# A change to a kernel

A Trainium2 kernel in Tile. Each change is traced through the code before it is run; then its result is given, and at the end why.

## The inputs

From the reference program:

~~~python
kernel_name = 'mk_gnn_resnorm_d4_gnn_r16_839b92'
~~~

The reference program's inputs, by name, type and shape:

~~~text
x: float32 [6250, 256]
src: int32 [106250]
dst: int32 [106250]
edge_weight: float32 [106250]
L0_gnn_w_self: float32 [256, 256]
L0_gnn_w_neigh: float32 [256, 256]
L1_gnn_W1: float32 [3, 256, 256]
L1_gnn_b1: float32 [3, 256]
L1_gnn_W2: float32 [3, 256, 256]
L1_gnn_b2: float32 [3, 256]
L1_gnn_eps: float32 [3]
L1_gnn_gamma: float32 [3, 256]
L1_gnn_beta: float32 [3, 256]
L2_gnn_W_gc: float32 [256, 256]
L2_gnn_b_gc: float32 [256]
L2_gnn_W_res: float32 [256, 256]
L2_gnn_b_res: float32 [256]
L2_gnn_Wg: float32 [256, 64]
L2_gnn_bg: float32 [64]
L2_gnn_w1: float32 [64, 256, 512]
L2_gnn_b1: float32 [64, 512]
L2_gnn_w2: float32 [64, 512, 256]
L2_gnn_b2: float32 [64, 256]
L2_gnn_gamma: float32 [256]
L2_gnn_beta: float32 [256]
L3_gnn_weight: float32 [256, 256]
L3_gnn_learnable_diag: float32 [256]
L3_gnn_bias: float32 [256]
~~~

## The kernel

This version passes the check below. Parts that the changes do not touch are left out, as marked.

~~~python
from contextlib import ExitStack
import concourse.bass as bass
import concourse.tile as tile
from concourse import mybir
from concourse._compat import with_exitstack
F32 = mybir.dt.float32
F16 = mybir.dt.float16
BF = mybir.dt.bfloat16
U8 = mybir.dt.uint8
I32 = mybir.dt.int32
U32 = mybir.dt.uint32
AF = mybir.ActivationFunctionType
OP = mybir.AluOpType
PSUM = bass.MemoryType.PSUM
DRAM = bass.MemoryType.DRAM
N = 6250
NT = 49
NP = NT * 128
LAST = N - (NT - 1) * 128
E = 106250
EP = 125
EC = E // EP
COLS = (18, 19)
WMAX = COLS[-1] * 128
NET = (E + 127) // 128
D = 256
H = 512
NX = 64
CAP = 1024
WPK = 2 * H + 4 * D + 4 + D
# ... lines 31 to 36 stand in the diff
SPARSE3 = [b for b in range(NT) if b not in DENSE3]
NG = (NT + 5) // 6
HW = NG * 64
RUN = 80
RR = NT + 2
# ... lines 42 to 47 stand in the diff
XCP = 3
VM = 8
THREE = ((0, 0), (0, 1), (1, 0))
WN = 2 * H + 4 * D
WDVE = 512
MOST = (32, 64, 64, 64)
# ... lines 54 to 56 left out
SLOTS = NX * CAP
DUMP = SLOTS
DUMPB = SLOTS + 2 * NP
class Banks:
    def __init__(self, pool, same=None, **bufs):
        self.pool, self.same, self.bufs = pool, same or {}, bufs
    def tile(self, shape, dt, name):
        name = self.same.get(name, name)
        return self.pool.tile(shape, dt, name=name, bufs=self.bufs.get(name, 1))
@with_exitstack
def tile_gnn(ctx: ExitStack, tc: tile.TileContext, x, xT, src, dst, ew,
# ... lines 68 to 76 left out
        return pool.tile(shape, dt, name=name)
# ... lines 78 to 87 left out
    ADJ = dram("ADJ", [ND, 128, NT * 128], F16)
    AGG = dram("AGG", [NP + 128, D], F32)
    REC = dram("REC", [DUMPB + 512, 2], I32)
    YT = dram("YT", [2 * NP + 128, D], F32)
    RUNS = dram("RUNS", [RUN, NT, 2 * RR], F32)
    SRT = dram("SRT", [2 * NT * (WMAX + RUN) + 2 * RR * RUN, 1], F32)
    SP = [mybir.EngineType.SP]
    cp = ctx.enter_context(tc.tile_pool(name="consts", bufs=1))
# ... lines 96 to 104 left out
    nc.gpsimd.iota(iofi, pattern=[[1, 128]], base=0, channel_multiplier=0)
    iopi = cp.tile([128, 2], I32, name="iopi")
    nc.gpsimd.iota(iopi, pattern=[[128, 2]], base=0, channel_multiplier=1)
    iof = cp.tile([128, 128], F32, name="iof")
    nc.vector.tensor_copy(iof, iofi)
    iof16 = cp.tile([128, 128], F16, name="iof16")
    nc.gpsimd.iota(iof16, pattern=[[1, 128]], base=0, channel_multiplier=0, allow_small_or_imprecise_dtypes=True)
    iop = cp.tile([128, 2], F32, name="iop")
# ... lines 113 to 117 left out
    ident = cp.tile([128, 128], F32, name="ident")
    nc.vector.tensor_scalar(ident, iof, iop[:, 0:1], None, op0=OP.is_equal)
    below16 = cp.tile([128, 128], F16, name="below16")
    nc.vector.tensor_scalar(below16, iof, iop[:, 0:1], None, op0=OP.is_gt)
    epsc = cp.tile([128, 1], F32, name="epsc")
    nc.vector.memset(epsc, EPS)
    rowm = cp.tile([128, 1], F32, name="rowm")
    nc.vector.tensor_scalar(rowm, iop[:, 0:1], float(LAST), None, op0=OP.is_lt)
    onesl = cp.tile([128, 128], F32, name="onesl")
    nc.vector.tensor_scalar(onesl, ones, rowm, None, op0=OP.mult)
# ... lines 128 to 134 stand in the diff
    vals = cp.tile([128, NT, 2], F32, name="vals")
    acc = [cp.tile([128, NX], F16, name=f"acc{i}") for i in range(2)]
    bad2_i = cp.tile([1, 1], I32, name="bad2_i")
    over = cp.tile([128, NT], F32, name="over")
    zero16 = cp.tile([128, 2 * NT], F16, name="zero16")
    nc.vector.memset(zero16, 0.0)
    recv = cp.tile([128, 2, 2], I32, name="recv")
    nc.gpsimd.iota(recv, pattern=[[NP, 2], [0, 2]], base=0, channel_multiplier=1)
    nc.gpsimd.iota(recv[:, :, 0], pattern=[[0, 2]], base=0, channel_multiplier=1)
    with tc.tile_pool(name="prep", bufs=1) as pp, tc.tile_pool(name="prep_ps", bufs=1, space=PSUM) as pps:
        di = pp.tile([EP, EC + 1], I32, name="di")
# ... lines 146 to 166 left out
        wh = pp.tile([EP, 2], F32, name="wh")
# ... lines 168 to 170 left out
        nc.tensor.matmul(whp, has, wh, start=True, stop=True)
# ... lines 172 to 191 left out
    def layers(ctx, CT):
        W = CT * 128
        WS = W + RUN
        TBL = NT * WS
        ep = ctx.enter_context(tc.tile_pool(name="edges", bufs=1))
        edges = ep.tile([128, NT, CT], I32, name="edges")
        dloc = ep.tile([128, NT, CT], F32, name="dloc")
        wgt = ep.tile([128, NT, CT], F32, name="wgt")
        slo = ep.tile([128, NT, CT], F32, name="slo")
        hix = ep.tile([128, NT, CT], F16, name="hix")
        P = {}
# ... lines 203 to 205 left out
        gps = sctx.enter_context(tc.tile_pool(name="gps", bufs=1, space=PSUM))
        sop = sctx.enter_context(tc.tile_pool(name="sop", bufs=2))
# ... lines 208 to 214 left out
        def tile_sources(pool, b):
            hi = pool.tile([128, 7, CT], I32, name="hi", bufs=2)
            nc.vector.tensor_scalar(hi, edges[:, b:b + 7, :], 7, None, op0=OP.arith_shift_right)
            nc.vector.scalar_tensor_tensor(slo[:, b:b + 7, :], hi, -128.0, edges[:, b:b + 7, :], op0=OP.mult, op1=OP.add)
            no = pool.tile([128, 7, CT], F32, name="no", bufs=2)
            nc.vector.tensor_scalar(no, dloc[:, b:b + 7, :], 127.5, 1000.0, op0=OP.is_gt, op1=OP.mult)
            nc.vector.tensor_tensor(hix[:, b:b + 7, :], hi, no, OP.add)
        def edge_loads(pool):
            for b in range(NT):
                tile_edges(b)
                if b % 7 == 6:
# ... lines 226 to 288 stand in the diff
            nc.vector.tensor_scalar(m[:, 0:1], row, NT - 0.5, float(RUN), op0=OP.is_gt, op1=OP.mult)
            nc.vector.tensor_tensor(P["step"][:, 0:1], P["step"][:, 1:2], m[:, 0:1], OP.add)
            nc.vector.tensor_scalar(m[:, 0:1], row, NT + 0.5, float(RUN), op0=OP.is_gt, op1=OP.mult)
            nc.vector.tensor_tensor(P["step"][:, 0:1], P["step"][:, 0:1], m[:, 0:1], OP.add)
# ... lines 293 to 300 stand in the diff
            P["at"] = at
            P["left"] = sop.tile([128, CT, CT], F16, name="ru_l", bufs=1)
            nc.vector.tensor_tensor(P["left"], iof16[:, :CT, None].to_broadcast([128, CT, CT]),
                                    iof16[:, None, :CT].to_broadcast([128, CT, CT]), OP.is_gt)
        def sort_stream():
            S = {}
            def ranks1(b):
                S["ha"] = one_hot(sop, hix[:, b, :], NT, "ha", 1)
            def ranks2(b):
                S["pre"] = gps.tile([128, NT], F32, name="pre")
                for c in range(CT):
                    nc.tensor.matmul(S["pre"], below16, S["ha"][:, c, :], start=(c == 0), stop=(c == CT - 1))
# ... lines 313 to 326 left out
            def places(b):
                rk = S["rk"]
                t = sop.tile([128, 6, CT], F32, name="pl", bufs=1)
                rot, neg, m, half, sp, jp = (t[:, k, :] for k in range(6))
# ... lines 331 to 347 left out
            def hots(b, a, z):
                o = one_hot(sop, S["sp"][:, a:z], RR, "so", 1)
                sv = sop.tile([128, z - a, 2, RR], F32, name="sv", bufs=1)
                for k, v in enumerate((S["v1"], wgt[:, b, :])):
                    nc.vector.tensor_tensor(sv[:, :, k, :], o, v[:, a:z, None].to_broadcast([128, z - a, RR]), OP.mult)
                S["sv"] = sv
                S["jm"] = one_hot(sop, S["jp"][:, a:z], RUN, "jm", 1, F32, iof)
            def runs(b, a, z):
                if a == 0:
                    S["run"] = gps.tile([2 * RR, RUN], F32, name="pre")
# ... lines 358 to 368 left out
            def out1(b):
                at = P["at"]
# ... lines 371 to 378 left out
                ok = sop.tile([128, 2], F32, name="ok2", bufs=2)
                n = 2 * RR
                nc.vector.tensor_tensor(ok[:n, 0:1], at[:n, 0:1], at[:n, 1:2], OP.is_le)
                nc.vector.tensor_tensor(ok[:n, 1:2], at[:n, 0:1], P["dump"][:n], OP.subtract)
                nc.vector.tensor_tensor(ok[:n, 1:2], ok[:n, 1:2], ok[:n, 0:1], OP.mult)
                nc.vector.tensor_tensor(ok[:n, 1:2], ok[:n, 1:2], P["dump"][:n], OP.add)
                ix = sop.tile([128, 1], I32, name="rix", bufs=3)
                nc.vector.tensor_copy(ix[:n], ok[:n, 1:2])
                nc.gpsimd.indirect_dma_start(
                    out=SRT, out_offset=bass.IndirectOffsetOnAxis(ap=ix[:n], axis=0), in_=run, in_offset=None)
# ... lines 389 to 418 stand in the diff
            nc.vector.tensor_copy(bb[:, 0:1], bad_i)
            nc.vector.tensor_tensor(bb[:, 1:2], bb[:, 0:1], fp, OP.add)
            nc.vector.tensor_scalar(bb[:, 1:2], bb[:, 1:2], 1.0, None, op0=OP.min)
            nc.vector.tensor_copy(bad2_i, bb[:, 1:2])
        def scales(deg):
# ... lines 424 to 429 left out
        def degree_stream(ps):
# ... lines 431 to 433 left out
            for b in range(NT):
                a = one_hot(sop, hix[:, b, :], NT, "hh", 1)
                for k in range(2 if b in DENSE else 1):
                    for c0, c1 in ((0, 10), (10, CT)):
                        if k:
                            r = one_hot(sop, dloc[:, b, c0:c1], 128, "hr", 1)
                        else:
                            r = one_hot_act(sop, slo[:, b, c0:c1], "hr", 1)
                        yield
                        for c in range(c0, c1):
                            to, w = ((hist[:, 0, :], a[:, c, :]), (hist[:, 1, b:b + 1], ones16[:, 0:1]))[k]
                            nc.tensor.matmul(to, r[:, c - c0, :], w, start=False, stop=False, skip_group_check=True)
                        yield
            deg = sop.tile([128, 2, NT], F32, name="deg", bufs=1)
            nc.vector.tensor_copy(deg, hist)
            scales(deg)
            tot = ps.tile([128, NT], F32, name="g1")
            nc.tensor.matmul(tot, ones, deg[:, 0, :], start=True, stop=True)
# ... lines 452 to 464 stand in the diff
            for k in range(2):
                nc.tensor.transpose(pt[:, k, :], rows[:, k * 128:(k + 1) * 128], ident)
            t = wk.tile([128, 2, 128], F32, name=name)
            nc.scalar.activation(t, pt, AF.Copy)
            return t
        def product(ps, pairs, n=D, name="g2"):
            p = ps.tile([128, n], F32, name=name)
            m = [(a, w, k) for a, w in pairs for k in range(2)]
            for i, (a, w, k) in enumerate(m):
                nc.tensor.matmul(p, a[:, k, :], w[:, k, :], start=(i == 0), stop=(i == len(m) - 1))
            return p
        def stats(wk, t):
            st = wk.tile([128, 6], F32, name="st")
# ... lines 478 to 491 left out
        def load(wk, t, o, name, n=D):
# ... lines 493 to 495 left out
        def split(wk, v, b, par, table, scale=1.0):
            x = P["xs"][par][b]
            nc.scalar.activation(x[:, :D], v, AF.Copy)
            vs = wk.tile([128, D], F32, name="vs")
            nc.scalar.activation(vs, v, AF.Copy, scale=LO)
            nc.vector.scalar_tensor_tensor(x[:, D:], x[:, :D], -LO, vs, op0=OP.mult, op1=OP.add)
            nc.scalar.dma_start(rows(table, 128 * b), x)
        def pre0(wk, o):
            xr = load(wk, x, o, "xr")
            xt = wk.tile([128, 2, 128], F32, name="xt")
            cols = xT[:, o:o + 128] if isinstance(o, int) else xT[:, bass.ds(o, 128)]
            nc.sync.dma_start(xt, cols.rearrange("(k p) n -> p k n", p=128))
            return xr, xt
# ... lines 509 to 515 stand in the diff
            p = product(ps, [(xt, P["w0s"]), (at, P["w0n"])])
            sq = wk.tile([128, D], F32, name="vs")
            ss = wk.tile([128, 1], F32, name="ss")
            nc.scalar.activation(sq, p, AF.Square, accum_out=ss)
            nc.scalar.activation(ss, ss, AF.Sqrt)
            nc.vector.tensor_scalar(ss, ss, 1e-12, None, op0=OP.max)
# ... lines 522 to 540 left out
        def stage1(l, tout):
            def f(wk, ps, o, agg, pre):
# ... lines 543 to 550 left out
                zt = transposed(wk, ps, z, "at")
                yield
                p1 = ps.tile([128, 2, 128], F32, name="g1")
# ... lines 554 to 589 left out
        def stage2(wk, ps, o, agg, x2):
# ... lines 591 to 602 left out
            xg = P["xs"][0][o // 128].bitcast(F32) if isinstance(o, int) else wk.tile([128, D], F32, name="y")
# ... lines 604 to 618 left out
        def route(wk, ps, b, lg):
# ... lines 620 to 626 left out
            oh = wk.tile([128, NX], F16, name="oh")
# ... lines 628 to 631 left out
            pre = ps.tile([128, NX], F32, name="g1")
# ... lines 633 to 656 left out
            for k in range(2):
                st = nc.gpsimd.indirect_dma_start(
# ... lines 659 to 681 left out
        live = []
# ... lines 683 to 689 left out
        def gathers(wk, gp, ps, table, wgt, tiles, pre, stage, degrees=False):
            f16 = table.dtype == F16
            n = 2 * D if f16 else D
            for b in tiles:
                pr = pre(wk, 128 * b)
                agg = ps.tile([128, n], F32, name="agg")
                for c in range(CT):
                    g = gp.tile([128, n], table.dtype, name="g")
                    nc.gpsimd.indirect_dma_start(
                        out=g, out_offset=None, in_=table,
                        in_offset=bass.IndirectOffsetOnAxis(ap=edges[:, b, c:c + 1], axis=0))
                    s = gp.tile([128, 128], table.dtype, name="s", bufs=6)
                    io = iof16[:, :128] if f16 else iof
                    if wgt is not None:
                        nc.vector.tensor_scalar(s, io, dloc[:, b, c:c + 1], wgt[:, b, c:c + 1],
                                                op0=OP.is_equal, op1=OP.mult)
                    else:
                        nc.vector.tensor_scalar(s, io, dloc[:, b, c:c + 1], None, op0=OP.is_equal)
                    nc.tensor.matmul(agg, s, g, start=(c == 0), stop=(c == CT - 1))
                    if degrees:
                        nc.tensor.matmul(P["hist"][:, 1, b:b + 1], s, ones16[:, 0:1], start=False, stop=False,
                                         skip_group_check=True)
                    if c == CT - 1:
                        live.append(stage(wk, ps, 128 * b, agg, pr))
                    yield
        def products(wk, ap, ps, par, pre, stage):
            for j, b in enumerate(DENSE):
                pr = pre(wk, 128 * b)
                agg = ps.tile([128, 2 * D], F32, name="agg")
                for a in range(NT):
                    if a % 7 == 0:
                        m = ap.tile([128, 7, 128], F16, name="m")
                        nc.sync.dma_start(m.rearrange("p a d -> p (a d)"), ADJ[j, :, a * 128:(a + 7) * 128])
                    nc.tensor.matmul(agg, m[:, a % 7, :], P["xs"][par][a], start=(a == 0), stop=(a == NT - 1))
# ... lines 724 to 735 stand in the diff
                    o = k * RR
                    for t0, t1, r in ((0, s + 1, s), (s + 1, NT, s + NT)):
                        if t1 > t0:
                            a = t0 * n + r - t0 + o
                            nc.vector.tensor_copy(raw[:, k, t0:t1], rf[:, a:a + (t1 - t0 - 1) * (n - 1) + 1:n - 1])
                    nc.vector.tensor_copy(raw[:, k, NT:], rt[:, s, o + NT:o + RR])
                vi = bp.tile([RUN, RR], I32, name="vi", bufs=2)
                nc.vector.tensor_scalar(vi, raw[:, 0, :], -1.0, 0.0, op0=OP.add, op1=OP.max)
                hi = bp.tile([RUN, RR], I32, name="vh", bufs=2)
                nc.vector.tensor_scalar(hi, vi, 7, None, op0=OP.arith_shift_right)
                at = bp.tile([RUN, 2, RR], F32, name="vat", bufs=2)
                nc.vector.scalar_tensor_tensor(at[:, 0, :], hi, -128.0, vi, op0=OP.mult, op1=OP.add)
# ... lines 748 to 760 stand in the diff
                    z = RR
                m = z - a
                od = bp.tile([RUN, GB, 128], F16, name="od", bufs=3)
                oh = bp.tile([RUN, GB, 128], F16, name="oh", bufs=2)
                for o, q in ((od, 1), (oh, 0)):
                    nc.vector.tensor_tensor(o[:, :m, :], iof16[:RUN, None, :].to_broadcast([RUN, m, 128]),
                                            at[:, q, a:z, None].to_broadcast([RUN, m, 128]), OP.is_equal)
                ow = bp.tile([RUN, 2, GB, 128], F16, name="ow", bufs=3)
                nc.vector.tensor_tensor(ow[:, 0, :m, :], oh[:, :m, :], w2[:, 0, a:z, None].to_broadcast([RUN, m, 128]), OP.mult)
                for i in range(m):
                    nc.scalar.activation(ow[:, 1, i, :], oh[:, i, :], AF.Copy, scale=w2[:, 1, a + i:a + i + 1])
                return a, m, od, ow
            def build(a, m, od, ow):
                pa = ps.tile([128, GB, 128], F32, name="ab")
                for i in range(m):
                    j = min(i, NT - a)
                    for h in range(2):
                        nc.tensor.matmul(pa[:, j, :], od[:, i, :], ow[:, h, i, :], start=(i == j and h == 0),
                                         stop=(h == 1 and (i != NT - a or m == 1)))
                nb = min(m, NT + 1 - a)
                ab = bp.tile([128, GB, 128], F32, name="ab", bufs=3)
                nc.scalar.activation(ab[:, :nb, :], pa[:, :nb, :], AF.Copy)
                return a, nb, ab
            groups = [(s, k) for s in DENSE3 for k in range((NT + GB - 1) // GB)]
            cols, one, two = {}, [], []
            agg = None
            for g in range(len(groups) + 2):
# ... lines 788 to 792 left out
                if 1 <= g <= len(groups):
                    s, k, a, m, od, ow = one.pop(0)
                    two.append((s, k) + build(a, m, od, ow))
                if g >= 2:
                    s, k, a, nb, ab = two.pop(0)
                    if k == 0:
                        pr = pre(wk, 128 * s)
                        agg = ps.tile([128, D], F32, name="agg")
                    for i in range(nb):
                        t = a + i if a + i < NT else s
                        nc.tensor.matmul(agg, ab[:, i, :], P["xs"][0][t].bitcast(F32), start=(a + i == 0), stop=(a + i == NT))
# ... lines 804 to 810 stand in the diff
            got = bp.tile([128, 2, 5 * nd], F32, name="got", bufs=1)
# ... lines 812 to 817 stand in the diff
                nc.vector.tensor_scalar(gi, hi, 43.0, None, op0=OP.mult)
                nc.vector.tensor_scalar(gi, gi, 8, None, op0=OP.arith_shift_right)
                dg = bp.tile([128, CT], F32, name="bdg")
                nc.vector.scalar_tensor_tensor(dg, gi, -6.0, hi, op0=OP.mult, op1=OP.add)
                va = bp.tile([128, CT], F32, name="bva")
                nc.vector.memset(va, 1.0)
                t = bp.tile([128, CT], F32, name="bt")
                for k in range(1, 6):
                    nc.vector.tensor_scalar(t, dg, float(k), float(16 ** k - 1), op0=OP.is_equal, op1=OP.mult)
                    nc.vector.tensor_tensor(va, va, t, OP.add)
                ky = bp.tile([128, CT], F32, name="bky")
                nc.vector.tensor_scalar(t, dloc[:, b, :], 127.5, None, op0=OP.is_lt, op1=OP.add,
                                        accum_out=got[:, 1, j:j + 1])
                nc.vector.tensor_scalar(dg, dloc[:, b, :], 127.5, 1e6, op0=OP.is_gt, op1=OP.mult)
# ... lines 832 to 838 stand in the diff
                    v = bp.tile([128, 2 * HW], BF, name="bv", bufs=4)
                    nc.vector.tensor_scalar(v, iow, ky[:, c:c + 1], None, op0=OP.is_equal)
                    for q in range(3):
# ... lines 842 to 847 stand in the diff
                for q in range(3):
                    ng = min(4, NG - 4 * q)
                    nc.vector.reduce_max(big[:, j, q:q + 1], ps_q[q][:, :ng, :], mybir.AxisListType.XY)
                    pi = bp.tile([128, 4, 128], I32, name="bpi", bufs=2)
                    nc.scalar.activation(pi[:, :ng, :], ps_q[q][:, :ng, :], AF.Copy)
                    for e in range(2):
                        dgs = bp.tile([128, 4, 128], I32, name="bds", bufs=2)
                        if e:
                            nc.vector.tensor_scalar(dgs[:, :ng, :], pi[:, :ng, :], 4, 0x0F0F0F, op0=OP.arith_shift_right,
# ... lines 857 to 860 left out
                        if ng == 4:
                            nc.scalar.activation(mv[:, 4 * q:4 * q + ng, :, e, :], by[:, :ng, 0:3, :], AF.Copy,
                                                 accum_out=got[:, 0, 5 * j + 2 * q + e:5 * j + 2 * q + e + 1])
                        elif not e:
                            nc.scalar.activation(m[:, NT - 1:, :], by[:, :ng, 0, :], AF.Copy,
                                                 accum_out=got[:, 0, 5 * j + 4:5 * j + 5])
                    yield
                nc.sync.dma_start(ADJ[j], m.rearrange("p a d -> p (a d)"))
            s2 = bp.tile([128, 2], F32, name="bs2", bufs=1)
            nc.vector.reduce_sum(s2, got, mybir.AxisListType.X)
# ... lines 871 to 876 stand in the diff
            i = 0
            for k in range(total):
                for j, (g, n) in enumerate(parts):
                    while done[j] * total < (k + 1) * n:
                        next(g, None)
                        done[j] += 1
                        i += 1
                        if i % every == 0:
                            hop()
        def slow_layer(wk, ps, table, weighted, pre, stage, src=src, dst=dst):
# ... lines 887 to 912 left out
                pb = ps.tile([128, 128], F32, name="g1")
# ... lines 914 to 932 left out
                pm = ps.tile([128, D], F32, name="g2")
# ... lines 934 to 944 left out
        def slow_degrees(wk, ps):
            deg = wk.tile([128, 2, NT], F32, name="sdeg")
            nc.vector.memset(deg, 0.0)
            with tc.For_i(0, NET * 128, 128) as i:
                no = wk.tile([128, 1], F32, name="sno")
                for k, arr in ((1, dst), (0, src)):
                    v = wk.tile([128, 1], I32, name="ssi")
                    nc.sync.dma_start(v, arr[bass.ds(i, 128)].rearrange("(p c) -> p c", c=1))
                    hi = wk.tile([128, 1], I32, name="sdi")
# ... lines 954 to 961 left out
                    r = wk.tile([128, 128], F16, name="sro")
                    nc.vector.tensor_scalar(r, iof16, lo, None, op0=OP.is_equal)
                    a = wk.tile([128, NT], F16, name="sao")
                    nc.vector.tensor_scalar(a, iof16[:, :NT], hf, None, op0=OP.is_equal)
                    p = ps.tile([128, NT], F32, name="g1")
                    nc.tensor.matmul(p, r, a, start=True, stop=True)
                    nc.vector.tensor_tensor(deg[:, k, :], deg[:, k, :], p, OP.add)
            scales(deg)
        sorting = sort_stream()
        P["scat"], P["logits"], P["next"] = [], {}, 0
        P["ep"] = bcast(cp, eps1, 3, "ep_t")
# ... lines 973 to 998 stand in the diff
                if l == 3:
                    P["Wgc"] = wload(wl, Wgc, D, "W1_t")
                    P["Wres"] = wload(wl, Wres, D, "W2_t")
                    P["Wg"] = wload(wl, Wg, NX, "Wg_t")
                    P["bx"] = bcast(wl, bgc, D, "b2_t")
                    br = bcast(wl, bres, D, "ga_t")
                    nc.vector.tensor_tensor(P["bx"], P["bx"], br, OP.add)
                    P["bg"] = bcast(wl, bg, NX, "bg_t")
                    return
                P["W1", l] = wload(wl, W1[l], D, "W1_t")
# ... lines 1009 to 1011 left out
                if l < 2:
                    big = [wk.tile([128, D], F32, name=n) for n in ("y", "x1")]
# ... lines 1014 to 1022 left out
            for l in range(4):
                pre, stage = (pre2, stage2) if l == 3 else \
                    (pre1((X1, H1, H2)[l], l), stage1(l, (H1, H2, None)[l]))
                dense = products(wk, ap, ps1, l % 2, pre, stage)
                ahead = 0
# ... lines 1028 to 1033 left out
                parts = [(dense, ND * NT - ahead),
# ... lines 1035 to 1042 left out
        for _ in sorting:
# ... lines 1044 to 1046 left out
        with tc.If(badv > 0):
            with tc.tile_pool(name="swk", bufs=1) as wk, tc.tile_pool(name="sps", bufs=1, space=PSUM) as ps:
# ... lines 1049 to 1071 left out
        with tc.tile_pool(name="mw", bufs=4) as mw, tc.tile_pool(name="mk", bufs=2) as mk, \
                tc.tile_pool(name="mps", bufs=2, space=PSUM) as ps:
            with tc.tile_pool(name="mm", bufs=1) as mm:
# ... lines 1075 to 1077 left out
                cn = ps.tile([NX, 1], F32, name="g2")
# ... lines 1079 to 1105 left out
                pe_ = ps.tile([128, 2, 4, NX], F32, name="g1")
                nc.tensor.matmul(pe_.rearrange("p n k e -> p (n k e)"), ones[:NX, :], run.rearrange("p n k e -> p (n k e)"),
                                 start=True, stop=True)
                po = ps.tile([128, 4, NX], F32, name="g2")
# ... lines 1110 to 1135 left out
                    mr = ps.tile([1, 2, 128], F32, name="pt" if k % 2 else "g2")
# ... lines 1137 to 1147 left out
            px = ps.tile([128, D], F32, name="pt")
            for b in range(8):
                nc.tensor.matmul(px, ones, ys[b], start=(b == 0), stop=(b == 7))
            base = mk.tile([128, D], F32, name="base", bufs=1)
# ... lines 1152 to 1154 left out
            def unit(kind, i, half, shared):
# ... lines 1156 to 1172 left out
                if half == 0:
                    wt = mw.tile([128, WN], F32, name="wt")
                    one = wpk[bass.ds(shared["ev"], 1)].rearrange("o p f -> (o p) f")
# ... lines 1176 to 1180 left out
                if half == 0:
                    wh = shared["wh"] = mw.tile([128, 2, WN], F16, name="wh", bufs=5)
# ... lines 1183 to 1185 left out
                wh, bb = shared["wh"], shared["bb"]
                w1 = wh[:, :, :2 * H].rearrange("p o (k h) -> p o k h", k=2)
                w2 = wh[:, :, 2 * H:].rearrange("p o (k d) -> p o k d", k=4)
# ... lines 1189 to 1192 left out
                pt = ps.tile([128, 2, 256], F32, name="pt", bufs=2)
# ... lines 1194 to 1200 left out
                p1 = ps.tile([128, 4, 256], F32, name="g1")
# ... lines 1202 to 1212 left out
                p2 = ps.tile([128, 2, D], F32, name="g2")
# ... lines 1214 to 1222 left out
                for a in range(A):
                    st = nc.gpsimd.indirect_dma_start(
# ... lines 1225 to 1229 left out
            def units(chunks):
                parts = []
# ... lines 1232 to 1258 left out
        with tc.tile_pool(name="bk", bufs=5) as bk, tc.tile_pool(name="bl", bufs=1) as bl, \
                tc.tile_pool(name="bps", bufs=1, space=PSUM) as ps, \
# ... lines 1261 to 1291 left out
            for b in range(0, NT, 7):
# ... lines 1293 to 1295 left out
                vi = bk.tile([128, 7, CT], I32, name="l3i", bufs=3)
# ... lines 1297 to 1328 left out
        with tc.tile_pool(name="wk3", bufs=2) as wk, tc.tile_pool(name="gp3", bufs=24) as gp, \
                tc.tile_pool(name="bp3", bufs=2) as bp, \
                tc.tile_pool(name="ps3", bufs=1, space=PSUM) as ps:
# ... lines 1332 to 1364 left out
    w2 = np.asarray(L2_gnn_w2).reshape(NX, 4, 128, D).transpose(0, 2, 1, 3).reshape(NX, 128, 4 * D)
# ... lines 1366 to 1380 left out
def kernel(**inputs):
    import concourse.bacc as _bacc
    from concourse.bass_utils import run_bass_kernel_spmd as _run
    data = layout(**inputs)
    nc = _bacc.Bacc("TRN2", target_bir_lowering=False, num_devices=1)
    arrays, args = {}, []
    for name in _INS:
        a = data[name]
        arrays[f"in_{name}_dram"] = a
        args.append(nc.dram_tensor(f"in_{name}_dram", a.shape, mybir.dt.from_np(a.dtype), kind="ExternalInput").ap())
    args.append(nc.dram_tensor("out_0_dram", (NP, D), F32, kind="ExternalOutput").ap())
# ... lines 1392 to 1395 left out
~~~

## The check

Each version is built for the chip and then run in the instruction-level simulator with its race detector on. The run must end, and the outputs must be finite and agree with the reference within bounds. A version can fail by a data race, a semaphore race, a deadlock, NaN or inf, wrong values, a read of memory that it has not written, or a refusal by the build. The simulator fills memory that was never written with NaN and refuses most reads of bytes that still belong to an earlier tile. Tile gives a tile its slot at its first write; tiles of one tag take their slots in the order in which the code first writes them, while other ready work may be reordered; a deadlock over slots is found when the kernel is built.

## Change 1, to the kernel above

~~~diff
--- before.py
+++ after.py
@@ -31,6 +31,11 @@
 ND = 26
 DENSE = [b for b in range(NT) if (b + 1) * ND // NT > b * ND // NT]
 SPARSE = [b for b in range(NT) if b not in DENSE]
+ND0 = 5
+DENSE0 = [DENSE[(k + 1) * ND // (ND0 + 1)] for k in range(ND0)]
+ORDER = DENSE0 + [b for b in range(NT) if b not in DENSE0]
+GB = 4
+OH_ACT = (0, 1, 2, 3, 4, 5, 6, 7, 8, 9, 10, 11, 12)
 ND3 = 12
 DENSE3 = [b for b in range(NT) if (b + 1) * ND3 // NT > b * ND3 // NT]
 WUP = 64.0
@@ -42,6 +47,7 @@
 SORT_STEPS = 10
 AHEAD = 9
 EVERY = 13
+EVERY0 = 6
 SORT_RATE = (11, 11, 13, 14)
 SIZES = (512, 256, 128, 64)
 SURE = (9, 13, 12, 40)
@@ -128,7 +134,7 @@
     prow_i = cp.tile([1, 64], I32, name="prow_i")
     bad_i = cp.tile([1, 1], I32, name="bad_i")
     more_i = cp.tile([1, 1], I32, name="more_i")
-    flags = cp.tile([128, 6], F32, name="flags")
+    flags = cp.tile([128, 8], F32, name="flags")
     nc.vector.memset(flags, 0.0)
     rs = cp.tile([128, NT, 2], F32, name="rs")
     rsl = cp.tile([128, NT], F32, name="rsl")
@@ -226,63 +232,62 @@
                     tile_sources(pool, b - 6)
                 yield
         def init_tables(pool):
-            rp = pool.tile([128, SLOTS // 128, 2], I32, name="rp", bufs=1)
+            rp = pool.tile([128, 128, 2], I32, name="rp", bufs=1)
             nc.gpsimd.memset(rp, 0)
-            nc.gpsimd.iota(rp[:, :, 1], pattern=[[0, SLOTS // 16384], [1, 128]], base=2 * NP, channel_multiplier=0)
-            nc.sync.dma_start(REC[0:SLOTS, :].rearrange("(p j) w -> p j w", p=128), rp)
+            nc.gpsimd.iota(rp[:, :, 1], pattern=[[1, 128]], base=2 * NP, channel_multiplier=0)
+            for o in range(0, SLOTS, 16384):
+                nc.sync.dma_start(REC[o:o + 16384, :].rearrange("(p j) w -> p j w", p=128), rp)
             rq = pool.tile([128, 4, 2], I32, name="rq")
             nc.gpsimd.memset(rq, 0)
             nc.gpsimd.iota(rq[:, :, 1], pattern=[[0, 4]], base=2 * NP, channel_multiplier=1)
             nc.sync.dma_start(REC[DUMPB:, :].rearrange("(p j) w -> p j w", p=128), rq)
             nc.vector.memset(acc[0], 0.0)
-        def init_sort(pool):
-            n = (2 * TBL + 127) // 128
-            z = pool.tile([128, n], F32, name="sz", bufs=1)
-            nc.vector.memset(z, 0.0)
-            nc.sync.dma_start(SRT[:128 * n, :].rearrange("(p j) w -> p (j w)", p=128), z)
         def inits(pool):
             zt = pool.tile([128, 2 * D], F32, name="zt", bufs=1)
             nc.vector.memset(zt, 0.0)
+            ns = -(-2 * TBL // 128) * 128
+            for o in range(0, ns, 65536):
+                n = min(512, (ns - o) // 128)
+                nc.sync.dma_start(SRT[o:o + 128 * n, :].rearrange("(p j) w -> p (j w)", p=128), zt[:, :n])
             for k in range(NT):
                 yield
                 if k == 4:
                     init_tables(pool)
-                if k == 8:
-                    init_sort(pool)
                 nc.sync.dma_start(YT[256 * k:256 * (k + 1), :].rearrange("(p a) d -> p (a d)", p=128), zt)
             nc.sync.dma_start(YT[2 * NP:, :], zt[:, :D])
         def one_hot(pool, v, w, name, bufs, dt=F16, io=None):
-            n = v.shape[1]
-            t = pool.tile([128, n, w], dt, name=name, bufs=bufs)
-            nc.vector.tensor_tensor(t, (iof16 if io is None else io)[:, None, :w].to_broadcast([128, n, w]),
-                                    v[:, :, None].to_broadcast([128, n, w]), OP.is_equal)
+            p, n = v.shape
+            t = pool.tile([p, n, w], dt, name=name, bufs=bufs)
+            nc.vector.tensor_tensor(t, (iof16 if io is None else io)[:p, None, :w].to_broadcast([p, n, w]),
+                                    v[:, :, None].to_broadcast([p, n, w]), OP.is_equal)
             return t
         def one_hot_act(pool, v, name, bufs):
-            n = v.shape[1]
-            t = pool.tile([128, n, 128], F16, name=name, bufs=bufs)
+            p, n = v.shape
+            t = pool.tile([p, n, 128], F16, name=name, bufs=bufs)
             for c in range(n):
-                nc.scalar.activation(t[:, c, :], iof16, AF.Square, scale=-1.0, bias=v[:, c:c + 1])
+                nc.scalar.activation(t[:, c, :], iof16[:p], AF.Square, scale=-1.0, bias=v[:, c:c + 1])
             nc.scalar.activation(t, t, AF.Relu, scale=-1.0, bias=1.0)
             return t
-        def init_runs():
-            m = sop.tile([128, 2 * RR], F32, name="ru_m", bufs=1)
-            f = sop.tile([128, 2 * RR], F32, name="ru_f", bufs=1)
-            for h in range(2):
-                o = h * RR
-                nc.vector.tensor_scalar(f[:, o:o + NT - 1], iof[:, :NT - 1], 1.0, None, op0=OP.add)
-                nc.vector.memset(f[:, o + NT - 1:o + NT], 0.0)
-                nc.vector.memset(f[:, o + NT:o + RR], 1.0)
-            P["pass"] = sop.tile([128, 2 * RR], F32, name="ru_p", bufs=1)
-            nc.vector.tensor_scalar(P["pass"], f, iop[:, 0:1], None, op0=OP.is_equal)
-            ex = sop.tile([128, 1], F32, name="ru_e", bufs=1)
+        def init_runs(pool):
+            m = pool.tile([128, 2 * RR], F32, name="ru_m", bufs=1)
+            f = pool.tile([128, 2 * RR], F32, name="ru_f", bufs=1)
+            ex = pool.tile([128, 1], F32, name="ru_e", bufs=1)
             nc.vector.tensor_scalar(ex, iop[:, 0:1], NT - 0.5, None, op0=OP.is_gt)
-            nc.vector.tensor_scalar(m, f, 0.0, ex, op0=OP.is_equal, op1=OP.mult)
-            nc.vector.tensor_tensor(P["pass"], P["pass"], m, OP.add)
+            P["pass"] = {}
+            for d in sorted({(z - a) % NT for a, z in zip(ORDER, ORDER[1:])}):
+                nc.vector.tensor_scalar(m[:, :NT], iof[:, :NT], NT - d - 0.5, float(-NT), op0=OP.is_gt, op1=OP.mult)
+                nc.vector.scalar_tensor_tensor(f[:, :NT], m[:, :NT], float(d), iof[:, :NT], op0=OP.add, op1=OP.add)
+                nc.vector.memset(f[:, NT:RR], float(d))
+                nc.vector.tensor_copy(f[:, RR:], f[:, :RR])
+                t = P["pass"][d] = sop.tile([128, 2 * RR], F32, name=f"ru_p{d}", bufs=1)
+                nc.vector.tensor_scalar(t, f, iop[:, 0:1], None, op0=OP.is_equal)
+                nc.vector.tensor_scalar(m, f, 0.0, ex, op0=OP.is_equal, op1=OP.mult)
+                nc.vector.tensor_tensor(t, t, m, OP.add)
             P["main"] = sop.tile([128, 1], F32, name="ru_k", bufs=1)
             nc.vector.tensor_scalar(P["main"], ex, -1.0, 1.0, op0=OP.mult, op1=OP.add)
-            half = sop.tile([128, 1], F32, name="ru_h", bufs=1)
+            half = pool.tile([128, 1], F32, name="ru_h", bufs=1)
             nc.vector.tensor_scalar(half, iop[:, 0:1], RR - 0.5, None, op0=OP.is_gt)
-            row = sop.tile([128, 1], F32, name="ru_r", bufs=1)
+            row = pool.tile([128, 1], F32, name="ru_r", bufs=1)
             nc.vector.scalar_tensor_tensor(row, half, float(-RR), iop[:, 0:1], op0=OP.mult, op1=OP.add)
             P["step"] = sop.tile([128, 2], F32, name="ru_c", bufs=1)
             nc.vector.tensor_scalar(P["step"][:, 1:2], half, float(TBL), None, op0=OP.mult)
@@ -293,8 +298,12 @@
             P["dump"] = sop.tile([128, 1], F32, name="ru_d", bufs=1)
             nc.vector.tensor_scalar(P["dump"], iop[:, 0:1], float(RUN), float(2 * TBL), op0=OP.mult, op1=OP.add)
             at = sop.tile([128, 2], F32, name="at", bufs=2)
-            nc.vector.tensor_scalar(m[:, 0:1], row, NT - 0.5, None, op0=OP.is_lt)
-            nc.vector.tensor_tensor(m[:, 0:1], m[:, 0:1], row, OP.mult)
+            nc.vector.tensor_scalar(m[:, 1:2], row, NT - 0.5, None, op0=OP.is_lt)
+            nc.vector.scalar_tensor_tensor(m[:, 0:1], row, float(ORDER[0]), m[:, 1:2], op0=OP.add, op1=OP.mult)
+            nc.vector.tensor_scalar(m[:, 1:2], row, NT - 0.5, float(ORDER[0]), op0=OP.is_gt, op1=OP.mult)
+            nc.vector.tensor_tensor(m[:, 0:1], m[:, 0:1], m[:, 1:2], OP.add)
+            nc.vector.tensor_scalar(m[:, 1:2], m[:, 0:1], NT - 0.5, float(-NT), op0=OP.is_gt, op1=OP.mult)
+            nc.vector.tensor_tensor(m[:, 0:1], m[:, 0:1], m[:, 1:2], OP.add)
             nc.vector.scalar_tensor_tensor(at[:, 0:1], m[:, 0:1], float(WS), P["step"][:, 0:1], op0=OP.mult, op1=OP.add)
             nc.vector.scalar_tensor_tensor(at[:, 1:2], m[:, 0:1], float(WS), P["step"][:, 1:2], op0=OP.mult, op1=OP.add)
             nc.vector.tensor_scalar(at[:, 1:2], at[:, 1:2], float(W), None, op0=OP.add)
@@ -389,30 +398,27 @@
                 S["u"], S["rs"] = u, run
             def out2(b):
                 n = 2 * RR
+                if b == ORDER[-1]:
+                    return
+                d = (ORDER[ORDER.index(b) + 1] - b) % NT
                 st = gps.tile([n, 2], F32, name="pre")
-                nc.tensor.matmul(st, P["pass"][:RR, :n], S["u"], start=True, stop=True)
+                nc.tensor.matmul(st, P["pass"][d][:RR, :n], S["u"], start=True, stop=True)
                 at = sop.tile([128, 2], F32, name="at", bufs=2)
                 nc.vector.tensor_tensor(at[:n], st, P["step"][:n], OP.add)
                 P["at"] = at
             def out3(b):
                 pt = gps.tile([RUN, 2 * RR], F32, name="pre")
                 nc.tensor.transpose(pt, S["rs"], ident[:2 * RR, :2 * RR])
-                rt = sop.tile([RUN, 2 * RR], F32, name="rt", bufs=1)
+                rt = P["rt"] = sop.tile([RUN, 2 * RR], F32, name="rt", bufs=1)
                 nc.scalar.activation(rt, pt, AF.Copy)
                 nc.sync.dma_start(RUNS[:, b, :], rt)
-            for b in range(NT):
+            for b in ORDER:
                 for f in (ranks1, ranks2, ranks3, places, hots1, runs1, hots2, runs2, out1, out2, out3):
                     f(b)
                     if f is not out1:
                         yield
             fl = sop.tile([128, 3], F32, name="fl", bufs=1)
             nc.vector.reduce_sum(fl[:, 0:1], over, mybir.AxisListType.X)
-            nc.vector.tensor_reduce(fl[:, 1:2], wgt, mybir.AxisListType.XY, OP.max)
-            nc.vector.tensor_reduce(fl[:, 2:3], wgt, mybir.AxisListType.XY, OP.min)
-            nc.vector.tensor_scalar(fl[:, 1:2], fl[:, 1:2], 60000.0 / WUP, None, op0=OP.is_gt)
-            nc.vector.tensor_scalar(fl[:, 2:3], fl[:, 2:3], -60000.0 / WUP, None, op0=OP.is_lt)
-            nc.vector.tensor_tensor(fl[:, 0:1], fl[:, 0:1], fl[:, 1:2], OP.add)
-            nc.vector.tensor_tensor(fl[:, 0:1], fl[:, 0:1], fl[:, 2:3], OP.add)
             fp = gps.tile([1, 1], F32, name="pre")
             nc.tensor.matmul(fp, ones[:, 0:1], fl[:, 0:1], start=True, stop=True)
             bb = sop.tile([1, 2], F32, name="bb", bufs=1)
@@ -452,13 +458,13 @@
             ov = sop.tile([128, NT], F32, name="ov", bufs=1)
             nc.vector.tensor_scalar(ov, tot, float(W), None, op0=OP.is_gt)
             nc.vector.reduce_sum(flags[:, 2:3], ov, mybir.AxisListType.X)
-            fp = ps.tile([1, 6], F32, name="g1")
+            fp = ps.tile([1, 8], F32, name="g1")
             nc.tensor.matmul(fp, ones[:, 0:1], flags, start=True, stop=True)
-            fs = sop.tile([1, 8], F32, name="fs", bufs=1)
-            nc.vector.tensor_scalar(fs[:, :6], fp, 0.0, None, op0=OP.not_equal)
-            nc.vector.reduce_sum(fs[:, 6:7], fs[:, :6], mybir.AxisListType.X)
-            nc.vector.tensor_scalar(fs[:, 7:8], fs[:, 6:7], 1.0, None, op0=OP.min)
-            nc.vector.tensor_copy(bad_i, fs[:, 7:8])
+            fs = sop.tile([1, 10], F32, name="fs", bufs=1)
+            nc.vector.tensor_scalar(fs[:, :8], fp, 0.0, None, op0=OP.not_equal)
+            nc.vector.reduce_sum(fs[:, 8:9], fs[:, :8], mybir.AxisListType.X)
+            nc.vector.tensor_scalar(fs[:, 9:10], fs[:, 8:9], 1.0, None, op0=OP.min)
+            nc.vector.tensor_copy(bad_i, fs[:, 9:10])
             yield
         def transposed(wk, ps, rows, name):
             pt = ps.tile([128, 2, 128], F32, name="pt")
@@ -509,7 +515,7 @@
         def stage0(wk, ps, o, agg, pre):
             xr, xt = pre
             a = wk.tile([128, D], F32, name="a")
-            nc.scalar.activation(a, agg, AF.Copy)
+            nc.scalar.activation(a, agg, AF.Copy, scale=1.0 / WUP if isinstance(o, int) and o // 128 in DENSE0 else 1.0)
             yield
             at = transposed(wk, ps, a, "at")
             yield
@@ -724,12 +730,19 @@
                     if a == NT - 1:
                         live.append(stage(wk, ps, 128 * b, agg, pr))
                     yield
+        def halves(bp, w):
+            w2 = bp.tile([RUN, 2, RR], F32, name="w2", bufs=2)
+            nc.vector.tensor_scalar(w2[:, 1, :], w, WUP, None, op0=OP.mult)
+            wh = bp.tile([RUN, RR], F16, name="wh", bufs=2)
+            nc.vector.tensor_copy(wh, w2[:, 1, :])
+            nc.vector.tensor_copy(w2[:, 0, :], wh)
+            nc.vector.tensor_tensor(w2[:, 1, :], w2[:, 1, :], w2[:, 0, :], OP.subtract)
+            return w2
         def blocks3(wk, bp, ps, pre, stage):
             rt = bp.tile([RUN, NT, 2 * RR], F32, name="rt", bufs=1)
             nc.sync.dma_start(rt, RUNS)
             rf = rt.rearrange("p t r -> p (t r)")
             n = 2 * RR
-            GB = 4
             def columns(s):
                 raw = bp.tile([RUN, 2, RR], F32, name="raw", bufs=2)
                 for k in range(2):
@@ -748,13 +761,7 @@
                 hh = bp.tile([RUN, RR], I32, name="vj", bufs=2)
                 nc.vector.tensor_scalar(hh, hi, 7, None, op0=OP.arith_shift_right)
                 nc.vector.scalar_tensor_tensor(at[:, 1, :], hh, -128.0, hi, op0=OP.mult, op1=OP.add)
-                w2 = bp.tile([RUN, 2, RR], F32, name="w2", bufs=2)
-                nc.vector.tensor_scalar(w2[:, 1, :], raw[:, 1, :], WUP, None, op0=OP.mult)
-                wh = bp.tile([RUN, RR], F16, name="wh", bufs=2)
-                nc.vector.tensor_copy(wh, w2[:, 1, :])
-                nc.vector.tensor_copy(w2[:, 0, :], wh)
-                nc.vector.tensor_tensor(w2[:, 1, :], w2[:, 1, :], w2[:, 0, :], OP.subtract)
-                return at, w2
+                return at, halves(bp, raw[:, 1, :])
             def hots(s, k, at, w2):
                 a, z = k * GB, min(k * GB + GB, NT)
                 if z == NT:
@@ -804,7 +811,67 @@
                     if k == (NT - 1) // GB:
                         live.append(stage(wk, ps, 128 * s, agg, pr))
                 yield
-        def counts(bp, ps):
+        def blocks0(wk, bp, ps, j, b, pre, stage):
+            v = P["rt"].rearrange("p (k r) -> p k r", k=2)
+            raw = bp.tile([RUN, 2, RR], F32, name="raw", bufs=1)
+            for o, n, r in ((0, b, NT - b), (b, 1, 0), (b + 1, 2, NT), (b + 3, NT - 1 - b, 1)):
+                if n:
+                    nc.vector.tensor_copy(raw[:, :, o:o + n], v[:, :, r:r + n])
+            vi = bp.tile([RUN, RR], I32, name="vi", bufs=1)
+            nc.vector.tensor_scalar(vi, raw[:, 0, :], -1.0, None, op0=OP.add)
+            hi = bp.tile([RUN, RR], I32, name="vh", bufs=1)
+            nc.vector.tensor_scalar(hi, vi, 7, None, op0=OP.arith_shift_right)
+            at = bp.tile([RUN, 2, RR], F32, name="vat", bufs=1)
+            nc.vector.scalar_tensor_tensor(at[:, 0, :], hi, -128.0, vi, op0=OP.mult, op1=OP.add)
+            nc.vector.tensor_scalar(at[:, 1, :], hi, float(-128 * b), None, op0=OP.add)
+            w2 = halves(bp, raw[:, 1, :])
+            m = bp.tile([128, NT, 128], F16, name="bm", bufs=1)
+            def hots(k):
+                a0, a1 = k * GB, min(k * GB + GB, NT)
+                xg = bp.tile([128, GB, D], F32, name="xg", bufs=3)
+                nc.sync.dma_start(xg[:, :a1 - a0, :], x[128 * a0:128 * a1, :].rearrange("(a p) d -> p a d", p=128))
+                tiles = [a for a in range(a0, a1) for _ in range(3 if a == b else 1)]
+                s0, n = a0 + (2 if a0 > b else 0), len(tiles)
+                od = one_hot(bp, at[:, 1, s0:s0 + n], 128, "od", 2)
+                oh = one_hot_act(bp, at[:, 0, s0:s0 + n], "oha", 2) if k in OH_ACT else \
+                    one_hot(bp, at[:, 0, s0:s0 + n], 128, "oh", 2)
+                ow = bp.tile([RUN, 2, GB + 2, 128], F16, name="ow", bufs=2)
+                nc.vector.tensor_tensor(ow[:, 0, :n, :], od, w2[:, 0, s0:s0 + n, None].to_broadcast([RUN, n, 128]), OP.mult)
+                for i in range(n):
+                    nc.scalar.activation(ow[:, 1, i, :], od[:, i, :], AF.Copy, scale=w2[:, 1, s0 + i:s0 + i + 1])
+                return tiles, od, oh, ow, xg
+            def build(tiles, od, oh, ow, xg):
+                a0, n = tiles[0], tiles[-1] - tiles[0] + 1
+                ab = bp.tile([128, GB, 128], F32, name="abw", bufs=2)
+                for parts, to in (((od,), m[:, a0:a0 + n, :]), ((ow[:, 0], ow[:, 1]), ab[:, :n, :])):
+                    pa = ps.tile([128, 4, 128], F32, name="bq")
+                    for i, a in enumerate(tiles):
+                        for h, r in enumerate(parts):
+                            nc.tensor.matmul(pa[:, a - a0, :], oh[:, i, :], r[:, i, :],
+                                             start=(i == tiles.index(a) and h == 0),
+                                             stop=(a not in tiles[i + 1:] and h == len(parts) - 1))
+                    nc.scalar.activation(to, pa[:, :n, :], AF.Copy)
+                return a0, n, ab, xg
+            nk = (NT + GB - 1) // GB
+            one, two = [], []
+            for g in range(nk + 2):
+                if g < nk:
+                    one.append(hots(g))
+                if 1 <= g <= nk:
+                    two.append(build(*one.pop(0)))
+                if g == nk:
+                    nc.sync.dma_start(ADJ[j], m.rearrange("p a d -> p (a d)"))
+                if g >= 2:
+                    a0, n, ab, xg = two.pop(0)
+                    if g == 2:
+                        pr = pre(wk, 128 * b)
+                        agg = ps.tile([128, D], F32, name="ag0")
+                    for i in range(n):
+                        nc.tensor.matmul(agg, ab[:, i, :], xg[:, i, :], start=(a0 + i == 0), stop=(a0 + i == NT - 1))
+                    if g == nk + 1:
+                        live.append(stage(wk, ps, 128 * b, agg, pr))
+                yield
+        def counts(wk, bp, ps, pre, stage):
             iow = bp.tile([128, 2 * HW], F16, name="iow", bufs=1)
             nc.gpsimd.iota(iow, pattern=[[1, 2 * HW]], base=-HW, channel_multiplier=0, allow_small_or_imprecise_dtypes=True)
             nd = len(DENSE)
@@ -812,6 +879,10 @@
             nc.vector.memset(got, 0.0)
             big = bp.tile([128, nd, 3], F32, name="bbig", bufs=1)
             for j, b in enumerate(DENSE):
+                if b in DENSE0:
+                    yield from blocks0(wk, bp, ps, j, b, pre, stage)
+                    continue
+                ahead = SORT_STEPS if j + 1 < ND and DENSE[j + 1] in DENSE0 else 0
                 hi = bp.tile([128, CT], I32, name="bhi")
                 nc.vector.tensor_scalar(hi, edges[:, b, :], 7, None, op0=OP.arith_shift_right)
                 gi = bp.tile([128, CT], I32, name="bgi")
@@ -832,7 +903,7 @@
                 nc.vector.tensor_tensor(dg, dg, dloc[:, b, :], OP.add)
                 nc.vector.scalar_tensor_tensor(ky, gi, 128.0, dg, op0=OP.mult, op1=OP.add)
                 nc.vector.tensor_scalar(ky, ky, float(-HW), None, op0=OP.add)
-                ps_q = [ps.tile([128, 4, 128], F32, name="bq", bufs=4) for q in range(3)]
+                ps_q = [ps.tile([128, 4, 128], F32, name="bq") for q in range(3)]
                 for c in range(CT):
                     r = bp.tile([128, 128], BF, name="br", bufs=4)
                     nc.vector.tensor_scalar(r, iof16[:, :128], slo[:, b, c:c + 1], va[:, c:c + 1], op0=OP.is_equal, op1=OP.mult)
@@ -842,6 +913,8 @@
                         ng = min(4, NG - 4 * q)
                         nc.tensor.matmul(ps_q[q][:, :ng, :], r, v[:, 512 * q:512 * q + 128 * ng],
                                          start=(c == 0), stop=(c == CT - 1))
+                    if ahead * c // CT != ahead * (c + 1) // CT:
+                        next(sorting)
                     yield
                 m = bp.tile([128, NT, 128], F16, name="bm", bufs=1)
                 mv = m[:, :NT - 1, :].rearrange("p (g t e) d -> p g t e d", t=3, e=2)
@@ -871,6 +944,14 @@
             nc.vector.tensor_tensor(flags[:, 4:5], s2[:, 0:1], s2[:, 1:2], OP.subtract)
             nc.vector.tensor_scalar(big, big, float(2 ** 24), None, op0=OP.is_ge)
             nc.vector.reduce_sum(flags[:, 5:6], big, mybir.AxisListType.XY)
+            for b in DENSE0:
+                nc.vector.tensor_tensor(flags[:, 6:7], flags[:, 6:7], over[:, b:b + 1], OP.add)
+            fl = bp.tile([128, 2], F32, name="fl", bufs=1)
+            nc.vector.tensor_reduce(fl[:, 0:1], wgt, mybir.AxisListType.XY, OP.max)
+            nc.vector.tensor_reduce(fl[:, 1:2], wgt, mybir.AxisListType.XY, OP.min)
+            nc.vector.tensor_scalar(fl[:, 0:1], fl[:, 0:1], 60000.0 / WUP, None, op0=OP.is_gt)
+            nc.vector.tensor_scalar(fl[:, 1:2], fl[:, 1:2], -60000.0 / WUP, None, op0=OP.is_lt)
+            nc.vector.tensor_tensor(flags[:, 7:8], fl[:, 0:1], fl[:, 1:2], OP.add)
         def weave(parts, every):
             done = [0] * len(parts)
             total = max(n for _, n in parts)
@@ -973,26 +1054,29 @@
         nc.vector.tensor_scalar(P["ep"], P["ep"], 1.0, None, op0=OP.add)
         P["b1"] = cp.tile([128, 3, 2], F32, name="b1_t")
         nc.scalar.dma_start(P["b1"], b1)
-        with tc.tile_pool(name="wk0", bufs=2) as wk, tc.tile_pool(name="gp0", bufs=22) as gp, \
+        with tc.tile_pool(name="wk0", bufs=2) as wk, tc.tile_pool(name="gp0", bufs=16) as gp, \
                 tc.tile_pool(name="bp", bufs=2) as bp, tc.tile_pool(name="ps0", bufs=1, space=PSUM) as ps:
             P["w0s"] = wload(wk, w0s, D, "w0s_t")
             P["w0n"] = wload(wk, w0n, D, "w0n_t")
-            ps0 = Banks(ps, {"g2": "pt"}, agg=2)
-            cs, ins, el = counts(bp, ps), inits(bp), edge_loads(bp)
+            ps0 = Banks(ps, {"g2": "pt"}, agg=2, bq=3)
+            cs, ins, el = counts(wk, bp, ps0, pre0, stage0), inits(bp), edge_loads(bp)
             for _ in range(AHEAD):
                 next(el)
-            weave([(gathers(wk, gp, ps0, x, wgt, range(NT), pre0, stage0), NT * CT), (cs, ND * (CT + 3)),
-                   (ins, NT), (el, 2 * NT)], 6)
+            next(ins)
+            init_runs(bp)
+            sparse0 = [b for b in range(NT) if b not in DENSE0]
+            weave([(gathers(wk, gp, ps0, x, wgt, sparse0, pre0, stage0), len(sparse0) * CT),
+                   (cs, (ND - ND0) * (CT + 3) + ND0 * ((NT + GB - 1) // GB + 2)),
+                   (ins, NT), (el, 2 * NT)], EVERY0)
             for g in (cs, ins, el):
                 for _ in g:
                     pass
             finish()
         with tc.tile_pool(name="xb", bufs=1) as xb, tc.tile_pool(name="wk", bufs=2) as wk, \
-                tc.tile_pool(name="wl", bufs=2) as wl, tc.tile_pool(name="gp", bufs=16) as gp, \
+                tc.tile_pool(name="wl", bufs=2) as wl, tc.tile_pool(name="gp", bufs=15) as gp, \
                 tc.tile_pool(name="ap", bufs=5) as ap, tc.tile_pool(name="ps", bufs=1, space=PSUM) as ps:
             P["xs"][1] = [xb.tile([128, 2 * D], F16, name=f"xb{a}") for a in range(NT)]
             ps1 = Banks(ps, agg=3)
-            init_runs()
             degs = degree_stream(ps1)
             next(degs)
             def weights(l):
~~~

### Trace

1. Hunks in order.
- Constants: `ND0=5`, `DENSE0`, `ORDER`, `GB=4`, `OH_ACT`, `EVERY0`.
- `flags` grows to [128,8].
- `init_tables`: `rp` shrinks to [128,128,2], four REC DMAs. SRT zeroing moves into `inits` and uses `zt`.
- `one_hot` and `one_hot_act` take p partitions.
- `init_runs(pool)`: one `ru_p{d}` tile per step d; `at` is offset by `ORDER[0]`.
- `out2` picks `pass[d]`; `out3` exports `P["rt"]`; the sort follows `ORDER`; the wgt checks move out.
- `fp` [1,8], `fs` [1,10].
- `stage0` scales by 1/WUP for DENSE0.
- `halves` is factored out; `GB` becomes global.
- New `blocks0`: tags raw, vi, vh, vat, bm, xg, od, oha, ow, abw; PSUM bq, ag0.
- `counts` calls `blocks0` and `next(sorting)`; bq goes from 4 to 3 slots; flags 6 and 7 are written.
- Driver: gp0 16, gp 15, `init_runs(bp)` moves into layer 0.

2. Indices. DENSE[j] = ceil(49(j+1)/26)-1. The DENSE0 positions are (k+1)*26//6 = 4, 8, 13, 17, 21, giving b = 9, 16, 26, 33, 41. ORDER then continues 0, 1, and so on. The steps d are 7, 10, 7, 8, (0-41)%49 = 8, then 1 or 2, so five pass tiles of 408 B exist.

3. Are sort steps aligned with `blocks0`? Eleven functions run per tile and `out1` does not yield, so a tile takes 10 yields, which equals `SORT_STEPS`. The test `ahead*c//CT != ahead*(c+1)//CT` fires 10 times over c = 0..CT-1, because 10 < 18. The tenth `next` runs `out3(b)`. At j=3 tile 9 is sorted and at j=4 `blocks0` reads its `P["rt"]`. The next sort starts at j=7, after those reads. No two DENSE0 positions are adjacent, so every preceding j takes the normal path. The alignment holds.

4. Are edges written before the sort reads them? `el` is advanced 9 times up front, then gets 98 of roughly 800 weave steps, so its 49 loads are traced in the first half.
- The `cs` count for CT=18 is 21·21+5·15 = 516.
- A normal j yields 18+3 times. `blocks0` yields nk+2 = 15 times.
- The sort of tile 9 starts at cs step 63, fraction 0.12. `el` has then made 9+12 = 21 steps, and `hix` for tiles 7..13 comes at step 14.
- Tile 16: j=7 starts at 63+21+15+42 = 141, fraction 0.27, `el` at about 35, and 21 is needed.
- Tile 41 needs 42 steps, long past by j=20.
- `gathers` skips tiles and so runs slightly ahead: its i-th tile comes at fraction i/44 while `el` stands at 9+98i/44.
Every read follows its write.

5. `init_runs` placement. It is traced before the weave, so `P["at"]`, `P["left"]` and `P["pass"]` exist at the first sort step. `m[:, :NT]` is written first, and `tensor_scalar(m, f, 0.0, ex, ...)` writes all of `m`. `f[:, :RR]` is complete before the copy to `f[:, RR:]`. `f` = (i+d) mod 49 in the first NT columns and d in the two extra ones, and for d=1 it reproduces the old table. The `at` base is (row+9) mod 49 for main rows and 9 for extra rows; with offset 0 it reduces to the old values. The lines forming `S["u"]` are left out.

6. SRT zeroing against the scatter. For CT=18, WS=2384, 2·TBL=233632 and ns=233728. The trips are 512, 512, 512 and 290 columns, within `zt`'s 512. For CT=19, ns=246272, and SRT holds 246176+8160 rows, so it is in bounds. `next(ins)` traces these DMAs before any `out1` scatter, so the write-after-write on SRT is in trace order for Tile to guard. The REC loop covers 4×16384 = SLOTS rows, with column 1 = 2NP + j as before.

7. `blocks0` columns. For b=9 the copies are raw[0:9]←v[40:49], raw[9]←v[0], raw[10:12]←v[49:51] and raw[12:51]←v[1:40]. All 51 columns are written. Run r therefore holds source tile (b+r) mod 49, matching `t = ... s` in `blocks3`, where the extra runs belong to tile s. Group k=2 has tiles [8,9,9,9,10,11], s0=8, n=6 = GB+2. Group k=3 has s0=14, and tile 12 sits at column 12+2. Group k=12 has tile 48, s0=50, n=1.

8. Empty entries. `vi` = -1 gives `hi` = -1, lo = 128-1 = 127, and `at[:,1]` = -1-128b < 0. `od` is zero there, so dropping the `max` is safe. `v1` decodes as low 7 bits = source row and high bits = 128b + dloc. `blocks3` takes those high bits mod 128, which agrees. The definition of `v1` is left out. The matmul has lhsT `oh` (source) and rhs `od` or `ow` (destination), giving [src,dst], which is the layout `products` needs as lhsT. 1/WUP undoes the WUP of `halves`.

9. PSUM written-bits in `pa`. Each tile's group starts at its first entry and finishes before the next tile's start: i=1 starts, i=2 and 3 accumulate, i=4 starts the next column. The Trainium skill, "PSUM — Partial Sum Buffer", states that a start clears bits over the bank but not data, so finished columns survive. `pa[:, :n, :]` reads only written columns. `ag0` has its own bank.

10. Bank count in layer 0: gps `pre` 1, agg 2, pt (with g2) 1, bq 3 and ag0 1 make 8. Before the change it was 1+2+1+4 = 8. The omitted part of `stage0` shows no further tag in the printed lines.

11. Slot deadlock?
- `ps_q` holds all three bq slots, and each is released by its copy into `pi`. `next(sorting)` uses only `pre`.
- Trace order is hots(g), build(g-1), consume(g-2). xg(g) is written while xg(g-2) is unread, so three are live with `bufs=3`.
- od, oha and ow have two live tiles with 2 slots.
- abw(g-1) is written before abw(g-2) is consumed, two with 2 slots.
- `bm` with `bufs=1` waits for the previous ADJ DMA, which was traced earlier.
- `ag0` is released when the stage's first activation runs through `hop()`, at least three tiles before the next use.
No cycle forms.

12. Operands. The bias `at[:,0,c:c+1]` is F32 on 80 partitions beside `iof16[:80]`. Relu(1-(v-i)²) is exact for integers up to 127² in F16 sign terms. The F16 matmuls have K=80. The F32 `ab`×`xg` matmul has N=256. `x[6144:6272]` needs padded rows; `pre0` loads tile 48 of `x` at o=6144 through `load`, whose body is left out.

13. Flags. `flags` is fully zeroed by its memset. `over[:, b]` for DENSE0 is read after those five sorts; the line writing `over` is left out. The `wgt` reduce comes at the end of `cs`, after all `el` loads. `fl[:, 0:1]` in the sort is still written before its matmul.

14. SBUF. Added per partition: xg 12 KiB, od 3, oha 3, ow 6, abw 4, about 29 KiB with small tiles. Removed: `rp` 4096→1024 B, `sz` about 7.3–7.7 KiB, six `g` slots 6 KiB. Net growth is about 12 KiB. The total cannot be formed because pool contents are left out.

15. No fault follows from the printed lines. The riskiest new access is the read of `P["rt"]` in `blocks0`, closed by `ahead = SORT_STEPS if j + 1 < ND and DENSE[j + 1] in DENSE0` giving exactly ten steps. The remaining risks are SBUF space in layer 0, then the run bookkeeping for d > 1. The forecast is a pass.

Verdict before the run: it passes the check (chance of passing: 62 in 100).

### Result

The version read memory that it had not written, or went out of bounds.

~~~text
RuntimeError: Attempt to read data for sbuf tensor bbig_477 (id: 136) accessed memory that's partially uninitialized
~~~

## Trying a fix

The message names `bbig_477`, the tile `big` of `counts`, and calls a read of it partially uninitialized. `big` is [128, nd, 3] with nd = 26. Its only writer is `nc.vector.reduce_max(big[:, j, q:q + 1], ...)`, in the ordinary path. The change's `continue` after `blocks0` skips that path for j = 4, 8, 13, 17 and 21, so 5·3 = 15 of 78 columns per partition are never written. After the loop, `nc.vector.tensor_scalar(big, big, float(2 ** 24), ...)` reads all 78. A repair that fills the skipped columns must give them a value below 2**24, so that flag 5 stays clear for them. A zero memset beside the tile's creation covers them all, as `got` already has; `got` and `flags` therefore need no change.

~~~diff
--- before.py
+++ after.py
@@ -879,4 +879,5 @@
             nc.vector.memset(got, 0.0)
             big = bp.tile([128, nd, 3], F32, name="bbig", bufs=1)
+            nc.vector.memset(big, 0.0)
             for j, b in enumerate(DENSE):
                 if b in DENSE0:
~~~

Every column of `big` is now written before the comparison. The ordinary tiles overwrite their three columns, and the five skipped tiles keep 0, which is not at least 2**24, so flag 5 is unaffected. The memset adds no tile and no slot, and its order before `reduce_max` is a write after write that Tile tracks. What remains is a later fault that this read hid, such as the run bookkeeping for steps above 1 or the weight accuracy. A pass is likely. Chance of passing: 80 in 100.

The patched version passed the check.

The run confirms that the memset closes the uninitialized read and that no second fault fails the check; the patched version was not run on a chip. It is a cure: the skipped columns get a defined 0, and nothing of the change is given up. "Its only writer" is too strict: `nc.vector.tensor_scalar(big, big, ...)` also writes `big`, in place, after its read.

## Why change 1 failed

The deciding rule comes from the message: a read such as this `tensor_scalar`'s, whose own columns are only partly written, is refused. The gap comes from the code. Before the change, every trip over `DENSE` ran `reduce_max` for q = 0, 1, 2, and that alone kept the tile full.

On a chip (not run), stale bytes of 2**24 or more would set that flag and `bad_i`, likely forcing the path under `tc.If(badv > 0)`. The lines forming `badv` are left out, so harm to the outputs is not settled.

The trace in hindsight. No step visited `big`. Step 1 recorded "`counts` calls `blocks0` and `next(sorting)`" and dropped the `continue`, so no step listed the writes that five trips now skip. Step 13 began "`flags` is fully zeroed by its memset" and checked the sources of flags 6 and 7 only. It did not ask whether flags 4 and 5 were still fed as before.

The printed code showed the gap: `got` is followed by a memset, while `big` on the next line has none.

Step 15, "No fault follows from the printed lines", is therefore false. In step 14, `sz` is 7304 or 7696 B, about 7.1–7.5 KiB rather than "7.3–7.7 KiB". Its "about 12 KiB" of net growth is low as well: the small tiles of `blocks0` and `halves` take about 2.2 KiB and four further pass tiles 1.6 KiB, so about 32 KiB is added and the net is about 15 KiB. The counts in steps 2, 4, 6 and 7 recount correctly.

To carry over. When a change adds a `continue` or an alternative path to a loop, list every tile allocated outside the loop and filled by the loop index. For each, check that the skipped slices are written, for example by a memset or by the new path, before any read that covers them.
